# A change to a kernel

A Trainium2 kernel in raw Bass. Each change is traced through the code before it is run; then its result is given, and at the end why.

## The inputs

From the reference program:

~~~python
kernel_name = 'mk_seq_postln_d2_jaxref_r2_342a64'
~~~

The reference program's inputs, by name, type and shape:

~~~text
L0_attn_x: float32 [8, 1024, 512]
L0_attn_Wq: float32 [512, 128]
L0_attn_bq: float32 [128]
L0_attn_Wk: float32 [512, 128]
L0_attn_bk: float32 [128]
L0_attn_Wv: float32 [512, 128]
L0_attn_bv: float32 [128]
L0_attn_Wa: float32 [512, 1]
L0_attn_ba: float32 [1]
L0_attn_Wb: float32 [512, 1]
L0_attn_bb: float32 [1]
L0_attn_Wg: float32 [512, 128]
L0_attn_bg: float32 [128]
L0_attn_Wo: float32 [128, 512]
L0_attn_bo: float32 [512]
L0_ffn_qweights: int32 [6, 512, 512]
L0_ffn_scales: float32 [6, 512, 32]
L0_ffn_biases: float32 [6, 512]
L0_ffn_lora_a: float32 [6, 32, 512]
L0_ffn_lora_b: float32 [6, 512, 32]
L0_ffn_ln_gamma: float32 [3, 512]
L0_ffn_ln_beta: float32 [3, 512]
L1_attn_Wq: float32 [512, 512]
L1_attn_Wkv: float32 [512, 128]
L1_attn_Wk: float32 [128, 512]
L1_attn_Wv: float32 [128, 0]
L1_attn_Wo: float32 [512, 512]
L1_attn_q_g: float32 [32]
L1_attn_k_g: float32 [32]
L1_ffn_U1: float32 [512, 128]
L1_ffn_V1: float32 [128, 2048]
L1_ffn_b1: float32 [2048]
L1_ffn_U2: float32 [2048, 128]
L1_ffn_V2: float32 [128, 512]
L1_ffn_b2: float32 [512]
~~~

## The kernel

This version passes the check below. Parts that the changes do not touch are left out, as marked.

~~~python
import math
from contextlib import ExitStack
import concourse.bass as bass
from concourse import mybir
F32 = mybir.dt.float32
F32R = mybir.dt.float32r
I32 = mybir.dt.int32
U8 = mybir.dt.uint8
ALU = mybir.AluOpType
ACT = mybir.ActivationFunctionType
P = 128
LN_EPS = 1e-5
LO_ROW = 32
def wait(eng, sem, value):
    if isinstance(value, int) and value <= 0:
        return
    eng.wait_ge(sem, value)
def wait_apart(eng, sem, value, settled):
    if not isinstance(value, int):
        value = eng.to_reg(value)
    eng.wait_ge(*settled)
    eng.wait_ge(sem, value)
def as_f32(ap):
    return ap.bitcast(F32)
# ... lines 25 to 41 left out
        batches, _, dim = shape
        self.LAYERS, self.KT, self.R = w["lora_b"].shape[0], dim // P, 512
# ... lines 44 to 50 left out
        at = self.small_at = self.base + self.LAYERS * layer
# ... lines 52 to 65 left out
def delta_rule_and_weights(nc, x, w, consts, masks, x1, q, kept):
    batches, steps, dim = x.shape
    width = w["Wq"].shape[1]
    KT = dim // P
    GB = 4
    GROUPS = batches // GB
    CHUNKS = steps // P
# ... lines 73 to 77 left out
    QLAYERS, QKT, RANK = kept.LAYERS, kept.KT, q["lora_b"].shape[2]
# ... lines 79 to 81 left out
    EARLY = 4
    assert QKT == KT == 4 and QLAYERS == 6 and GROUPS == 2 and STACK <= P
    with nc.cleanup_on_exit(), ExitStack() as ctx:
        at_of = {}
        def lay(at, entries, limit=None):
# ... lines 87 to 98 left out
        gate, khat, bv, DT, A, qkA, qkT, XZ, S, x_in, x_res = ([None] * GROUPS for _ in range(11))
# ... lines 100 to 132 left out
        lb, lb3 = lay(at_of["qkv"], [("lb", [P, QLAYERS * KT, RANK], F32), ("lb3", [P, QLAYERS * KT, 3, RANK], F32R)], at_of["a_rest"])
        half = [STACK, EARLY, dim]
        la_early, lbT_early, la_st_early = lay(at_of["w_lo"], [("la_early", half, F32R), ("lbT_early", half, F32R), ("la_st_early", half, F32)], at_of["x_res0"])
        half = [STACK, QLAYERS - EARLY, dim]
        la_st_late, la_late, lbT_late = lay(at_of["qkT1"], [("la_st_late", half, F32), ("la_late", half, F32R), ("lbT_late", half, F32R)], at_of["qkA1"])
        def of_layer(early, late, l):
            return early[:, l, :] if l < EARLY else late[:, l - EARLY, :]
        A_LO = slice(RANK, 2 * RANK)
        def bank(name):
            return ctx.enter_context(nc.psum_tensor(f"delta_{name}", [P, 512], F32))
        p_tr = [bank("p_tr0"), bank("p_tr1")]
        p_pj = [bank("p_pj0"), bank("p_pj1")]
        p_small = bank("p_small")
        p_wide = bank("p_wide")
        p_pair = [bank("p_pair0"), bank("p_pair1")]
# ... lines 148 to 165 left out
        def T_ps_of(h, i):
            return from_two((p_small, p_tr[0])[h][:, :], 0, i)
        def in_two(bank, i):
            return bank.rearrange("p (n z b) -> p n z b", z=2, b=2 ** i)
        def every_second(columns, z):
            return columns.rearrange("p (n z) -> p n z", z=2)[:, :, z]
        Y_ps_of = [p_wide[:, 0:P], p_tr[1][:, 0:P]]
        X_ps_of = [p[:, 0:P] for p in p_pair]
        last_ps_of = [p[:, 0:P].rearrange("p (y n) -> p y n", y=2) for p in p_pair]
        p_ab_row = p_tr[0][0:2, :].rearrange("p (s n) -> p s n", s=GB)
        p_ab_parts = p_tr[0][0:LO_ROW + 2, :].rearrange("p (s n) -> p s n", s=GB)
        p_a0 = p_tr[1][:, 0:GB]
        p_ab = p_tr[0][:, 0:2 * GB].rearrange("p (s z) -> p s z", z=2)
        names = """consts_in mask_in w_ident w_in b_in bo_in res_done w_hi_done w_lo_done w_ab_zero w_ab_done ab_low_done ab_sum_done bank_written seeded filled
            xT_ps xT_hi_done xT_lo_done ab_ps ab_row_done abT_ps row_zero proj_ps sq_done floor_done proj_done ab_done rn_done kbv_done
            qkT_ps qkT_done abc_ps a_first_done scan_done qkA_done kk_ps MnT_done M_ps W0_done
            x_ident mask_f32_done mask_ps mask_done M_both_done Y_ps L_done Z_ps Z_done X_ps X_done inverse_ps inverse_done KS_ps bR_done U_ps UT_ps wU_done UT_done PT_ps PT_done
            S_ps S_done O_ps og_done ogT_ps ogT_hi_done ogT_lo_done attn_ps z_done stats_done mv_done
            veps_done rstd_done x1_done x1_out""".split()
        s_ = {n: sem(n) for n in names}
        prep_names = """scale_in unit_done small_in b_all_in lb_in la_early_in la_late_in x_first lb_hi_done lb_lo_done la_hi_done la_lo_done lbT_ps lbT_done
            dequant_done rows_used wT_ps W_hi_done W_lo_done""".split()
        w_ = {n: sem(f"weights_{n}") for n in prep_names}
# ... lines 189 to 194 left out
        def order(text):
            pieces = []
            for word in text.split():
                what, *i = word.rstrip("'").split(".")
                i = tuple(int(v) for v in i)
                pieces.append((what, i if len(i) > 1 else i[0], word.count("'")))
            return pieces
        ORDER = order("""
            bv.0' xT.0 xT.1 KS.0' proj.0 stats.0'' stats.1'' stats.2'' sq.0 copy.0 U.0' xT.2 proj.1 norm.0'' stats.3'' norm.1'' sq.1 copy.1 PT.0' xT.3 norm.2'' norm.3''
            S.0' O.0' ab.0 root.0 proj.2 sq.2 copy.2 ogT.0' decay.0 kh.0
            proj.3 sq.3 root.1 qkT.0 qkT.1 copy.3 attn.0' A.0 kh.1 kk.0 attn.1' MnT.0 qkT.2 qkT.3 qkA.0 z.0' M.0 W0.0 attn.2' z.1' kk.1 attn.3' MnT.1 M.1 W0.1
            Y.1.0 T.1.0 Y.1.1 T.1.1 X.1.0 X.1.1
            Y.2.0 T.2.0 Y.2.1 T.2.1 X.2.0 X.2.1
            Y.3.0 T.3.0 Y.3.1 T.3.1 X.3.0 X.3.1
            Y.4.0 T.4.0 Y.4.1 T.4.1 X.4.0 X.4.1
            Y.5.0 T.5.0 Y.5.1 T.5.1 X.5.0 X.5.1
# ... lines 211 to 256 stand in the diff
                    if what in pieces and behind < len(rounds):
                        pieces[what](*rounds[behind], i)
            preparation((0, 0))
            preparation((0, 1), (0, 0))
# ... lines 261 to 271 stand in the diff
            sp.dma_start(x_in[0][:, :, :], rows(x, 0, 0)).then_inc(x_in_dma[0], 16)
            sp.wait_ge(s_["w_in"], 16 * 7)
            sp.dma_start(mask[:, :, :], masks.rearrange("p (l n) -> p l n", l=LEVELS)).then_inc(s_["mask_in"], 16)
            for g in range(1, GROUPS):
                sp.dma_start(x_in[g][:, :, :], rows(x, 0, g)).then_inc(x_in_dma[g], 16)
            for g in range(GROUPS):
                sp.dma_start(x_res[g][:, :, :], rows(x, 0, g)).then_inc(x_res_dma[g], 16)
# ... lines 279 to 282 left out
            def store(c, g):
                wait(sp, s_["x1_done"], GB * (GROUPS * c + g + 1))
                sp.dma_start(rows(x1, c, g), z[:, :, :]).then_inc(s_["x1_out"], 16)
            def load(c, g):
                wait(sp, s_["xT_ps"], GB * (GROUPS * c + g - 1))
                sp.dma_start(x_in[g][:, :, :], rows(x, c, g)).then_inc(x_in_dma[g], 16)
            def load_residual(c, g):
                sp.dma_start(x_res[g][:, :, :], rows(x, c, g)).then_inc(x_res_dma[g], 16)
            with sp.Fori(0, CHUNKS - 2) as c:
                for g in range(GROUPS):
                    load(c + 1, g)
# ... lines 294 to 303 stand in the diff
                for i in range(3):
                    sp.dma_start(st[i * RANK:(i + 1) * RANK, :, :], q["lora_a"][layers].rearrange("l r d -> r l d")).then_inc(w_[arrived], 16)
            sp.wait_ge(s_["w_hi_done"], 2)
# ... lines 307 to 318 stand in the diff
            sp.wait_ge(s_["qkT_ps"], GB * GROUPS * CHUNKS)
            sp.wait_ge(s_["kbv_done"], 5 * GROUPS * CHUNKS)
            sp.dma_start(lb[:, :, :], q["lora_b"].rearrange("l (k p) r -> p (l k) r", p=P)).then_inc(w_["lb_in"], 16)
            store(CHUNKS - 1, 0)
            sp.wait_ge(s_["inverse_ps"], 2 * GROUPS * CHUNKS)
            for i, l in enumerate(kept.BIAS_LAYERS):
                sp.dma_start(kept.b_all[:, i, :], q["biases"][l:l + 1, :].to_broadcast([P, dim])).then_inc(w_["b_all_in"], 16)
            sp.wait_ge(s_["PT_ps"], GROUPS * CHUNKS)
            load_la(la_st_late, slice(EARLY, QLAYERS), "la_late_in")
            sp.wait_ge(w_["rows_used"], 1)
            load_rows(4)
            sp.wait_ge(s_["S_done"], GB * GROUPS * CHUNKS)
# ... lines 331 to 334 left out
            load_rows(5)
            store(CHUNKS - 1, 1)
# ... lines 337 to 339 left out
            sp.wait_ge(s_["x1_out"], 16 * GROUPS * CHUNKS)
        @block.gpsimd
        def _(pool):
# ... lines 343 to 356 left out
            def root(c, g, h):
# ... lines 358 to 361 left out
            def identity(c, g, h):
# ... lines 363 to 368 left out
            def kh(c, g, h):
# ... lines 370 to 373 left out
                nc.gpsimd.tensor_tensor(rnb[:, half], rn[:, half], ab[:, half, 1], ALU.mult).then_inc(s_["rn_done"], 1)
            def qkA_(c, g, _):
# ... lines 376 to 378 left out
                nc.gpsimd.tensor_tensor(
                    qkA[g][:, :, :, :], qkT[g][:, :, 0:2, :],
                    A[g][:, :, :].unsqueeze(2).to_broadcast([P, GB, 2, P]), ALU.mult).then_inc(s_["qkA_done"], 1)
            def stats_(c, g, s):
# ... lines 383 to 385 left out
                pool.wait_ge(s_["veps_done"], done)
                nc.gpsimd.tensor_tensor(rstd[:, s:s + 1], veps[:, s:s + 1], minus_half[:, s:s + 1], ALU.pow).then_inc(s_["rstd_done"], 1)
            def residual(s):
                def piece(c, g, _):
                    if s == 0:
                        pool.wait_ge(x_res_dma[g], 16 * c + 16)
# ... lines 392 to 398 stand in the diff
                act.dma_start(w_st[:, :, j * P:(j + 1) * P], w[name].rearrange("(k p) c -> p k c", p=P)).then_inc(s_["w_in"], 16)
            for j, name in enumerate(("Wa", "Wb")):
                act.dma_start(w_st[:, :, PROJ + j:PROJ + j + 1], w[name].rearrange("(k p) c -> p k c", p=P), allow_slow_non_contiguous=True).then_inc(s_["w_in"], 16)
            act.dma_start(wo_st[:, :], w["Wo"]).then_inc(s_["w_in"], 16)
            at = 0
            for name in ("bq", "bk", "bv", "bg"):
# ... lines 405 to 415 left out
            def seed(c, g, s):
                n = GROUPS * c + g
                if s < 2:
                    wait(act, s_["z_done"], GB * (n - 1) - 1 + s)
                else:
                    act.wait_ge(s_["proj_done"], GB * n + s - 1)
                nc.scalar.activation(p_pj[s % 2][:, :], b_all[:, :], ACT.Copy).then_inc(s_["seeded"], 1)
            def xT(c, g, s):
                act.wait_ge(s_["xT_ps"], GB * (GROUPS * c + g) + s + 1)
                nc.scalar.activation(xT_hi[:, s, :, :], tr4[s % 2], ACT.Copy).then_inc(s_["xT_hi_done"], 1)
                seed(c, g, s)
            def square(c, g, s):
# ... lines 428 to 430 left out
                nc.scalar.activation(sq[:, :], p_pj[s % 2][:, P:2 * P], ACT.Square,
                                     accum_out=ss[:, s:s + 1]).then_inc(s_["sq_done"], 1)
            def copy_(c, g, s):
                nc.scalar.activation(qkv[:, s, :], p_pj[s % 2][:, 0:3 * P], ACT.Copy)
                nc.scalar.activation(gate[g][:, s, :], p_pj[s % 2][:, 3 * P:4 * P], ACT.Sigmoid).then_inc(s_["proj_done"], 1)
# ... lines 436 to 441 left out
            def decay(c, g, _):
                act.wait_ge(s_["abT_ps"], GROUPS * c + g + 1)
                nc.scalar.activation(ab[:, :, :], p_ab, ACT.Copy).then_inc(s_["ab_done"], 1)
            def U(c, g, _):
# ... lines 446 to 451 left out
            def ogT(c, g, _):
# ... lines 453 to 461 left out
            def lb_hi(c, g, i):
                act.wait_ge(w_["lb_in"], 16)
                part = slice(2 * KT * i, 2 * KT * (i + 1))
                nc.scalar.activation(lb3[:, part, 0:2, :], lb[:, part, :].unsqueeze(2).to_broadcast([P, 2 * KT, 2, RANK]), ACT.Copy).then_inc(w_["lb_hi_done"], 1)
            def la_hi(c, g, l):
                act.wait_ge(w_["la_early_in" if l < EARLY else "la_late_in"], 48)
                nc.scalar.activation(of_layer(la_early, la_late, l), of_layer(la_st_early, la_st_late, l), ACT.Copy).then_inc(w_["la_hi_done"], 1)
            def lbT_(c, g, l):
                act.wait_ge(w_["lbT_ps"], l + 1)
                nc.scalar.activation(of_layer(lbT_early, lbT_late, l), ring_bank("lbT", l)[0:STACK, :], ACT.Copy).then_inc(w_["lbT_done"], 1)
# ... lines 472 to 476 left out
                      "lb_hi": lb_hi, "la_hi": la_hi, "lbT": lbT_, "tile": tile})
        @block.vector
        def _(dve):
            dve.wait_ge(s_["w_hi_done"], 2)
            nc.vector.tensor_tensor(w_lo[:, :, :], w_st[:, :, 0:PROJ], as_f32(w_hi[:, :, 0:PROJ]), ALU.subtract).then_inc(s_["w_lo_done"], 1)
            dve.wait_ge(s_["w_ab_zero"], 1)
            nc.vector.tensor_copy(w_ab[:, :, 0:2], w_st[:, :, PROJ:]).then_inc(s_["w_ab_done"], 1)
            nc.vector.tensor_tensor(w_ab[:, :, LO_ROW:], w_st[:, :, PROJ:], as_f32(w_hi[:, :, PROJ:]), ALU.subtract).then_inc(s_["w_ab_done"], 1)
            nc.vector.tensor_tensor(wo_lo[:, :], wo_st[:, :], as_f32(wo_hi[:, :]), ALU.subtract).then_inc(s_["w_lo_done"], 1)
            settled = (s_["filled"], FILLED)
            dve.wait_ge(*settled)
            def xT(c, g, s):
                dve.wait_ge(s_["xT_hi_done"], GB * (GROUPS * c + g) + s + 1)
                nc.vector.tensor_tensor(xT_lo[:, s, :, :], tr4[s % 2], as_f32(xT_hi[:, s, :, :]),
                                        ALU.subtract).then_inc(s_["xT_lo_done"], 1)
# ... lines 492 to 497 left out
            def root(c, g, h):
# ... lines 499 to 508 left out
            def kh(c, g, h):
# ... lines 510 to 521 left out
            def bv_(c, g, _):
                nc.vector.tensor_tensor(bv[g][:, :, :], qkv[:, :, 2 * P:3 * P], ab[:, :, 1:2].to_broadcast([P, GB, P]), ALU.mult).then_inc(s_["kbv_done"], 1)
# ... lines 524 to 548 left out
            def Y(c, g, at):
# ... lines 550 to 552 left out
            def X(c, g, at):
# ... lines 554 to 556 left out
            def inverse(c, g, h):
# ... lines 558 to 562 left out
            def KS(c, g, _):
# ... lines 564 to 566 left out
                nc.vector.tensor_tensor(bR[:, :, :], bv[g][:, :, :], wide, ALU.subtract).then_inc(s_["bR_done"], 1)
            def U(c, g, _):
                dve.wait_ge(s_["U_ps"], GROUPS * c + g + 1)
                nc.vector.tensor_tensor(wU[:, :, :], pair4[0], DT[g][:, :, P - 1:P].to_broadcast([P, GB, P]), ALU.mult).then_inc(s_["wU_done"], 1)
            def PT_(c, g, _):
                dve.wait_ge(s_["PT_ps"], GROUPS * c + g + 1)
                nc.vector.tensor_tensor(PT[:, :, :], wide, DT[g][:, :, :], ALU.mult).then_inc(s_["PT_done"], 1)
            def O(c, g, _):
# ... lines 575 to 577 left out
                for s in range(GB):
                    dve.wait_ge(s_["S_ps"], 2 * n + s // 2 + 1)
                    nc.vector.scalar_tensor_tensor(S[g][:, s, :, :], S[g][:, s, :, :], A[g][:, s, P - 1:P], pair[s // 2][:, s % 2, :, :],
                                                   ALU.mult, ALU.add).then_inc(s_["S_done"], 1)
            def ogT(c, g, _):
                dve.wait_ge(s_["ogT_hi_done"], GROUPS * c + g + 1)
                nc.vector.tensor_tensor(ogT_lo[:, :, :], small, as_f32(ogT_hi[:, :, :]), ALU.subtract).then_inc(s_["ogT_lo_done"], 1)
            def z_(c, g, s):
# ... lines 586 to 590 left out
                nc.vector.tensor_tensor(z[:, s, :], p_pj[s % 2][:, :], x_res[g][:, s, :], ALU.add).then_inc(s_["z_done"], 1)
            def stats_(c, g, s):
                n = GROUPS * c + g
                dve.wait_ge(s_["z_done"], GB * n + s + 1)
                nc.vector.bn_stats(stats[:, s, :], z[:, s, :]).then_inc(s_["stats_done"], 1)
                wait_apart(dve, s_["stats_done"], GB * n + s + 1, settled)
                nc.vector.bn_aggr(mv[:, s, :], stats[:, s, :]).then_inc(s_["mv_done"], 1)
            def norm(c, g, s):
                done = GB * (GROUPS * c + g) + s + 1
                dve.wait_ge(s_["mv_done"], done)
                dve.wait_ge(s_["rstd_done"], done)
                nc.vector.tensor_scalar(z[:, s, :], z[:, s, :], mv[:, s, 0:1], rstd[:, s:s + 1],
                                        ALU.subtract, ALU.mult).then_inc(s_["x1_done"], 1)
            def unit_(c, g, _):
                dve.wait_ge(w_["scale_in"], 16)
                nc.vector.tensor_scalar(scale[:, :, :, :], scale[:, :, :, :], 1.0 / QUANT_STEP, None, ALU.mult).then_inc(w_["unit_done"], 1)
                dve.wait_ge(w_["unit_done"], 1)
            def dequant(c, g, i):
                l, k = i
                dve.wait_ge(q_in[l], 16)
# ... lines 611 to 629 stand in the diff
            pe.wait_ge(s_["filled"], FILLED)
            mm = nc.tensor.matmul
            for i in range(2):
                mm(p_pj[i][:, :], ident, ident4[:, :, :].rearrange("p s n -> p (s n)"), start=True, stop=True).then_inc(s_["bank_written"], 1)
            def xT(c, g, s):
                n = GROUPS * c + g
                if s == 0:
# ... lines 637 to 641 left out
                last.then_inc(s_["xT_ps"], 1)
            def proj(c, g, s):
# ... lines 644 to 648 left out
                out, cols = p_pj[s % 2][:, :], slice(0, PROJ)
# ... lines 650 to 665 left out
            def decay(c, g, _):
                n = GROUPS * c + g
                settled = (s_["filled"], FILLED)
                if not (isinstance(n, int) and n == 0):
                    wait_apart(pe, s_["PT_done"], n, settled)
# ... lines 671 to 674 left out
                mm(p_wide[:, :], row_a[:, :], a_rest[:, :, :].rearrange("p s n -> p (s n)"), start=True, stop=True)
# ... lines 676 to 700 left out
            def M(c, g, h):
                n = GROUPS * c + g
                pe.wait_ge(s_["MnT_done"], 2 * n + h + 1)
                if h == 0:
                    pe.wait_ge(s_["scan_done"], 2 * n + 2)
                    wait(pe, s_["S_done"], GB * n)
# ... lines 707 to 720 left out
            def Y(c, g, at):
# ... lines 722 to 727 left out
            def X(c, g, at):
# ... lines 729 to 733 left out
            def inverse(c, g, h):
# ... lines 735 to 740 left out
            def KS(c, g, _):
                n = GROUPS * c + g
                pe.wait_ge(s_["qkA_done"], n + 1)
                wait(pe, s_["S_done"], GB * (n - 1))
                for s in range(GB):
                    last = mm(wide[:, s, :], qkA[g][:, s, 1, :], S[g][:, s, 1, :], start=True, stop=True)
                last.then_inc(s_["KS_ps"], 1)
            def U(c, g, _):
# ... lines 749 to 762 left out
            def O(c, g, _):
                n = GROUPS * c + g
                for s in range(GB):
                    mm(small[:, s, :], qkA[g][:, s, 0, :], S[g][:, s, 0, :], start=s == 0, stop=False, skip_group_check=True)
                pe.wait_ge(s_["PT_done"], n + 1)
                for s in range(GB):
                    last = mm(small[:, s, :], PT[:, s, :], khat[g][:, s, :], start=False, stop=s == GB - 1, skip_group_check=True)
# ... lines 770 to 778 left out
            def ogT(c, g, _):
                pe.wait_ge(s_["og_done"], GROUPS * c + g + 1)
                for s in range(GB):
                    last = nc.tensor.transpose(small[:, s, :], og[:, s, :], ident)
                last.then_inc(s_["ogT_ps"], 1)
            def attn(c, g, s):
                n = GROUPS * c + g
                pe.wait_ge(s_["ogT_lo_done"], n + 1)
                if s >= 2:
# ... lines 788 to 793 stand in the diff
                mm(out, ogT_lo[:, s, :], wo_hi[:, :], start=False, stop=True).then_inc(s_["attn_ps"], 1)
            def lbT_(c, g, l):
                if l == 0:
                    pe.wait_ge(w_["lb_lo_done"], 1)
                ring_free(pe, "lbT", l)
                for k in range(KT):
                    last = nc.tensor.transpose(ring_bank("lbT", l)[0:STACK, k * P:(k + 1) * P], as_f32(lb3[:, KT * l + k, :, :]).rearrange("p c r -> p (c r)"), ident)
                last.then_inc(w_["lbT_ps"], 1)
            def tile(c, g, i):
# ... lines 803 to 808 left out
                    last = mm(out[:, k * P:(k + 1) * P], rows_of[l % 4][:, k, j * P:(j + 1) * P], ident, start=k == 0, stop=False, is_transpose=True, skip_group_check=True)
                if j == KT - 1:
                    last.then_inc(w_["rows_used"], 1)
                if j == 0:
                    pe.wait_ge(w_["la_lo_done"], l + 1)
                    pe.wait_ge(w_["lbT_done"], l + 1)
                mm(out[:, :], of_layer(la_early, la_late, l)[:, j * P:(j + 1) * P], of_layer(lbT_early, lbT_late, l), start=False, stop=True,
# ... lines 816 to 822 stand in the diff
def quantised_and_low_rank_steps(nc, x1, w, x3, w_last, out, kept):
    batches, chunk_steps, dim = x1.shape
    KT = dim // P
    LAYERS = kept.LAYERS
    BLOCKS = LAYERS // 2
    R = kept.R
    RT = R // P
# ... lines 830 to 832 left out
    with nc.cleanup_on_exit(), ExitStack() as ctx:
        at = [kept.free_at]
# ... lines 835 to 856 left out
        stats = per_stream("stats", [P, RT, 6])
# ... lines 858 to 861 left out
        names = """seeded x_out xT_ps h_part h_hi_done h_lo_done h_biased lin_ps stats_done mv_done var_done
            rstd_done lin_read yT_ps gelu_done g_lo_done mlp_ps h_new z_ps z_done x3_done""".split()
        S = [{n: sem(f"{n}_{m}") for n in names} for m in range(STREAMS)]
# ... lines 865 to 867 left out
        ORDER = []
# ... lines 869 to 900 left out
        def moved(order, piece, after):
            order = [p for p in order if p != piece]
# ... lines 903 to 910 left out
        def run(eng, stages, order, closing):
            for what, m, b, i, behind in order:
                if not behind and what in stages:
                    stages[what](0, m, b, i)
            with eng.Fori(1, STEPS) as t:
                for what, m, b, i, behind in order:
                    if what in stages:
                        stages[what](t - behind, m, b, i)
            for word in closing.split():
                what, _, i = word.partition(".")
                i = int(i or 0)
                if what == "leave":
                    stages[what](STEPS - 1, 1, LAST, i)
                else:
                    stages[what](i)
        PRODUCTS = [piece for piece in ORDER if piece[0] in ("up", "down", "leave")]
        assert len(PRODUCTS) % len(lin) == 0
        lin_of = {piece[:4]: lin[n % len(lin)] for n, piece in enumerate(PRODUCTS)}
        def lin_free(eng, t, *piece):
            n = [p[:4] for p in PRODUCTS].index(piece) - len(lin)
            what, m, b, i, behind = PRODUCTS[n]
            t = t + PRODUCTS[n + len(lin)][4] - behind - (n < 0)
            signal, count = {"up": ("lin_read", RT * (BLOCKS * t + b) + i + 1),
                             "down": ("h_part", KT * ((BLOCKS - 1) * t + b) + i + 1),
                             "leave": ("z_done", RT * t + i + 1)}[what]
            wait(eng, S[m][signal], count)
# ... lines 937 to 943 left out
        SEED_AHEAD = 2
        ORDER_ACT = []
        for n, piece in enumerate(ORDER):
            if piece in PRODUCTS:
                what, m, b, i, behind = PRODUCTS[(PRODUCTS.index(piece) + SEED_AHEAD) % len(PRODUCTS)]
# ... lines 949 to 958 left out
        def _(sp):
            def load(t, m):
                sp.wait_ge(S[m]["z_ps"], RT * t)
                sp.dma_start(x_in[m][:, :, :], rows(x1, t, m)).then_inc(x_in_dma[m], 16)
            def load_residual(t, m):
                sp.wait_ge(S[m]["yT_ps"], KT * BLOCKS * (t + 1))
                sp.dma_start(y[m][:, :, :], rows(x1, t, m)).then_inc(y_in_dma[m], 16)
            def store(t, m):
                sp.wait_ge(S[m]["x3_done"], RT * t + RT)
                sp.dma_start(rows(x3, t, m), y[m][:, :, :]).then_inc(S[m]["x_out"], 16)
# ... lines 969 to 986 left out
        def _(pool):
            nc.gpsimd.memset(minus_half[:, :], -0.5).then_inc(filled, 1)
            mlp["fill"]()
            def scale_of(t, m, b, r, factor, add):
# ... lines 991 to 996 left out
                nc.gpsimd.tensor_tensor(rstd[m][:, c], var[m][:, c], minus_half[:, c], ALU.pow).then_inc(s["rstd_done"], 1)
# ... lines 998 to 1004 left out
        def _(act):
            def enter(t, m, b, k):
                s = S[m]
                act.wait_ge(s["xT_ps"], KT * t + k + 1)
# ... lines 1009 to 1022 left out
            def seed(t, m, b, r):
                lin_free(act, t, "up", m, b, r)
                nc.scalar.activation(lin_of["up", m, b, r][:, :], b_all[:, BIAS_LAYERS.index(2 * b), :], ACT.Copy).then_inc(S[m]["seeded"], 1)
# ... lines 1026 to 1035 left out
        def _(dve):
            dve.wait_ge(filled, 1)
            def split_h(t, m, at, k, src):
                s = S[m]
                dve.wait_ge(s["h_hi_done"], KT * (BLOCKS * t + at) + k + 1)
                nc.vector.tensor_tensor(h_lo[m][:, k, :], src, as_f32(h_hi[m][:, k, :]), ALU.subtract).then_inc(s["h_lo_done"], 1)
            def enter(t, m, b, k):
                split_h(t, m, 0, k, tr[k][:, :])
            def row_stats(t, m, b, r, src):
                s = S[m]
                n = RT * ((BLOCKS + 1) * t + b) + r
                nc.vector.bn_stats(stats[m][:, r, :], src).then_inc(s["stats_done"], 1)
                wait_apart(dve, s["stats_done"], n + 1, (filled, 1))
                nc.vector.bn_aggr(mv[m][:, r, :], stats[m][:, r, :]).then_inc(s["mv_done"], 1)
            def up(t, m, b, r):
# ... lines 1051 to 1055 left out
                for e in ([r - 1] if r else []) + ([r] if r == RT - 1 else []):
                    n = RT * ((BLOCKS + 1) * t + b) + e + 1
                    dve.wait_ge(s["mv_done"], n)
                    dve.wait_ge(s["rstd_done"], n)
                    nc.vector.tensor_scalar(y[m][:, e, :], lin_of["up", m, b, e][:, :], mv[m][:, e, 0:1], rstd[m][:, e:e + 1],
                                            ALU.subtract, ALU.mult).then_inc(s["lin_read"], 1)
            def turn(t, m, b, k):
# ... lines 1063 to 1065 left out
                nc.vector.tensor_tensor(g_lo[m][:, k, :], tr[k][:, :], as_f32(g_hi[m][:, k, :]), ALU.subtract).then_inc(s["g_lo_done"], 1)
            def down(t, m, b, k):
# ... lines 1068 to 1072 left out
                if b == 0:
                    dve.wait_ge(s["h_part"], n)
                    nc.vector.tensor_tensor(h(m, k), h(m, k), as_f32(h_lo[m][:, k, :]), ALU.add).then_inc(s["h_new"], 1)
# ... lines 1076 to 1079 left out
            def leave(t, m, b, r):
# ... lines 1081 to 1084 left out
                nc.vector.tensor_tensor(y[m][:, r, :], lin_of["leave", m, b, r][:, :], y[m][:, r, :], ALU.add).then_inc(s["z_done"], 1)
                dve.wait_ge(s["z_done"], RT * t + r + 1)
                row_stats(t, m, BLOCKS, r, y[m][:, r, :])
                for e in ([r - 1] if r else []) + ([r] if r == RT - 1 else []):
                    n = RT * ((BLOCKS + 1) * t + BLOCKS) + e + 1
                    dve.wait_ge(s["mv_done"], n)
                    dve.wait_ge(s["rstd_done"], n)
                    nc.vector.tensor_scalar(y[m][:, e, :], y[m][:, e, :], mv[m][:, e, 0:1], rstd[m][:, e:e + 1],
                                            ALU.subtract, ALU.mult).then_inc(s["x3_done"], 1)
# ... lines 1094 to 1098 left out
        def _(pe):
            mm = nc.tensor.matmul
            def enter(t, m, b, k):
# ... lines 1102 to 1110 left out
                last.then_inc(s["xT_ps"], 1)
# ... lines 1112 to 1186 left out
def low_rank_mlp(nc, sem_of, x3, w, out, kept, rows, tr, last_leaves, dead, at_of):
    batches, chunk_steps, dim = x3.shape
    KT = dim // P
# ... lines 1190 to 1192 left out
    RT = R // P
    STEPS = batches * chunk_steps // R
    LAG = 3
    RING = LAG + 1
# ... lines 1197 to 1230 left out
    eps, minus_half, stats, mv, veps, rstd = lay(at_of["free"], [
# ... lines 1232 to 1239 left out
    s_ = {n: sem(n) for n in names}
# ... lines 1241 to 1269 left out
    def sync(sp):
# ... lines 1271 to 1273 left out
        def load(t, i):
            sp.wait_ge(s_["xT_ps"], KT * (2 * t + i - 1))
            sp.dma_start(x_in[i][:, :, :], rows(x3, t, i)).then_inc(x_in_dma[i], 16)
        def done(t, i):
            sp.wait_ge(s_["x_done"], RT * (2 * t + i + 1))
        def store(t, i):
            sp.dma_start(rows(out, t, i), z[i][:, :, :]).then_inc(x_out[i], 16)
# ... lines 1281 to 1299 left out
    def gpsimd(pool):
        pool.wait_ge(*FILLED)
        def scale(t, i, r):
# ... lines 1303 to 1306 left out
            nc.gpsimd.tensor_tensor(rstd[:, r:r + 1], veps[:, r:r + 1], minus_half[:, r:r + 1], ALU.pow).then_inc(s_["rstd_done"], 1)
        def residual(t, i):
            pool.wait_ge(x_res_dma[i], 16 * t + 16)
            for r in range(RT):
                nc.gpsimd.tensor_tensor(x_res[i][:, r, :], x_res[i][:, r, :], b2_all[:, :], ALU.add).then_inc(s_["res_done"], 1)
        def leave(t, i):
            for r in range(RT):
                scale(t, i, r)
            for r in range(RT):
                wait_apart(pool, s_["rstd_done"], RT * (2 * t + i) + r + 1, FILLED)
                nc.gpsimd.tensor_scalar(z[i][:, r, :], z[i][:, r, :], mv[:, r, 0:1], rstd[:, r:r + 1],
                                        ALU.subtract, ALU.mult).then_inc(s_["x_done"], 1)
# ... lines 1319 to 1326 left out
    def scalar(act):
# ... lines 1328 to 1330 left out
        def enter(u, k):
            act.wait_ge(s_["xT_ps"], KT * u + k + 1)
# ... lines 1333 to 1339 left out
        def step(t, i, first, last):
            u = 2 * t + i
            for f in range(FT):
# ... lines 1343 to 1346 left out
                if not first or f >= RING:
                    act.wait_ge(s_["g_used"], n - RING + 1)
# ... lines 1349 to 1360 left out
    def vector(dve):
        def low_part(n, i):
            dve.wait_ge(s_["w_hi_done"], HI_ORDER.index(n) + 1)
# ... lines 1364 to 1368 left out
            nc.vector.tensor_tensor(w_lo[n][at], w_st[n][at], as_f32(w_hi[n][at]), ALU.subtract).then_inc(s_[f"{n}_lo"], 1)
        def enter(u, k):
            dve.wait_ge(s_["xT_hi_done"], KT * u + k + 1)
            nc.vector.tensor_tensor(xT_lo[:, k, :], p_io[k % 2][:, :], as_f32(xT_hi[:, k, :]), ALU.subtract).then_inc(s_["xT_lo_done"], 1)
        def enter_p(u, i):
            dve.wait_ge(s_["p_hi_done"], u + 1)
            nc.vector.tensor_tensor(p_lo[i][:, :], p_p[:, :], as_f32(p_hi[i][:, :]), ALU.subtract).then_inc(s_["p_lo_done"], 1)
        def leave_q(u, i):
            dve.wait_ge(s_["q_hi_done"], u + 1)
            nc.vector.tensor_tensor(q_lo[:, :], p_q[i][:, :], as_f32(q_hi[:, :]), ALU.subtract).then_inc(s_["q_lo_done"], 1)
        def leave(t, i, r):
# ... lines 1380 to 1385 left out
            nc.vector.tensor_tensor(z[i][:, r, :], p_io[r % 2][:, :], x_res[i][:, r, :], ALU.add).then_inc(s_["z_done"], 1)
            dve.wait_ge(s_["z_done"], n)
            if r == 0:
                wait(dve, s_["x_done"], RT * u)
            nc.vector.bn_stats(stats[:, r, :], z[i][:, r, :]).then_inc(s_["stats_done"], 1)
            wait_apart(dve, s_["stats_done"], n, FILLED)
            nc.vector.bn_aggr(mv[:, r, :], stats[:, r, :]).then_inc(s_["mv_done"], 1)
        def step(t, i, first, last):
            u = 2 * t + i
            for f in range(FT):
# ... lines 1396 to 1399 left out
                nc.vector.tensor_tensor(g_lo[:, at, :], p_h[at][:, :], as_f32(g_hi[:, at, :]), ALU.subtract).then_inc(s_["g_lo_done"], 1)
# ... lines 1401 to 1411 left out
        def all_steps():
# ... lines 1413 to 1417 left out
            for r in range(RT):
                n = RT * (STEPS - 1) + r + 1
                dve.wait_ge(s_["mv_done"], n)
                dve.wait_ge(s_["rstd_done"], n)
                nc.vector.tensor_scalar(z[1][:, r, :], z[1][:, r, :], mv[:, r, 0:1], rstd[:, r:r + 1],
                                        ALU.subtract, ALU.mult).then_inc(s_["x_done"], 1)
        return {"xT": lambda k: enter(0, k), "P": lambda _: enter_p(0, 0), **{n: lambda i, n=n: low_part(n, i) for n in ("U1", "V1", "U2")}}, all_steps
    def tensor(pe):
# ... lines 1426 to 1430 left out
        def enter(t, i, k):
# ... lines 1432 to 1439 left out
            else:
                wait(pe, s_["z_done"], RT * (u - 1) - 1 + k)
            for r in range(RT):
                last = nc.tensor.transpose(p_io[k % 2][:, r * P:(r + 1) * P], x_in[i][:, r, k * P:(k + 1) * P], ident)
            last.then_inc(s_["xT_ps"], 1)
# ... lines 1445 to 1449 left out
        def q_part(u, i, e):
# ... lines 1451 to 1453 left out
            thrice(p_q[i][:, :], (w_hi["U2"][:, e, :], w_lo["U2"][:, e, :]), (g_hi[:, e % RING, :], g_lo[:, e % RING, :]), e == 0, e == FT - 1).then_inc(s_["g_used"], 1)
        def leave(u, r):
# ... lines 1456 to 1458 left out
            if r >= 2:
                pe.wait_ge(s_["z_done"], RT * u + r - 1)
            span = slice(r * P, (r + 1) * P)
            thrice(p_io[r % 2][:, :], (q_hi[:, span], q_lo[:, span]), (w_hi["V2"][:, :], w_lo["V2"][:, :]), True, True).then_inc(s_["z_ps"], 1)
        def step(t, i, first, last):
            u = 2 * t + i
            pe.wait_ge(s_["p_lo_done"], u + 1)
            for f in range(FT):
                cols = slice(f * P, (f + 1) * P)
                if not first or f >= RING:
                    pe.wait_ge(s_["g_lo_done"], FT * u + f - RING + 1)
# ... lines 1470 to 1476 left out
                thrice(p_h[f % RING][:, :], (w_hi["V1"][:, cols], w_lo["V1"][:, cols]), (p_hi[i][:, :], p_lo[i][:, :]), True, True).then_inc(s_["h_ps"], 1)
# ... lines 1478 to 1533 left out
~~~

## The check

Each version is built for the chip and then run in the instruction-level simulator with its race detector on. The run must end, and the outputs must be finite and agree with the reference within bounds. A version can fail by a data race, a semaphore race, a deadlock, NaN or inf, wrong values, a read of memory that it has not written, or a refusal by the build. The simulator fills memory that was never written with NaN and refuses most reads of bytes that still belong to an earlier tile.

## Change 1, to the kernel above

~~~diff
--- before.py
+++ after.py
@@ -211,46 +211,72 @@
             Y.6.0 T.6.0 Y.6.1 T.6.1 inverse.0 z.2' inverse.1 z.3'""")
         def dequants(*tiles):
             return [("dequant", tile, 0) for tile in tiles]
-        MORE = {("KS", 0, 1): [("unit", 0, 0)] + dequants((0, 0), (0, 1), (0, 2)),
-                ("xT", 3, 0): dequants((0, 3), (1, 0), (1, 1)),
-                ("ab", 0, 0): dequants((1, 2), (1, 3), (2, 0), (2, 1), (2, 2), (2, 3))}
-        for i in range(EARLY):
-            MORE["X", (i + 2, 1), 0] = [("la_hi", i, 0)]
-        for i in range(3):
-            MORE["Y", (i + 4, 0), 0] = [("lb_hi", i, 0)]
-        MORE["kh", 1, 0] = [("bv", 0, 0)]
-        for i in range(2):
-            MORE["X", (i + 2, 0), 0] = [("stats", i, 1)]
-            MORE["X", (i + 2, 1), 0] += [("norm", i, 1)]
-        MORE["z", 3, 1] = [("stats", 2, 1), ("stats", 3, 1), ("norm", 2, 1), ("norm", 3, 1)]
-        ORDER_LAST = []
-        for piece in ORDER:
-            ORDER_LAST += [piece] + MORE.get(piece, [])
+        def with_more(more):
+            order = []
+            for piece in ORDER:
+                order += [piece] + more.get(piece, [])
+            return order
+        ORDER_PREVIOUS = with_more({
+            ("norm", 1, 2): [("unit", 0, 0)] + dequants((0, 0)),
+            ("norm", 3, 2): dequants((0, 1)),
+            ("kh", 0, 0): dequants((0, 2), (0, 3))})
+        ORDER_LAST = with_more({
+            ("norm", 1, 2): dequants((1, 0)),
+            ("norm", 3, 2): dequants((1, 1)),
+            ("kh", 0, 0): dequants((1, 2), (1, 3)),
+            ("kh", 1, 0): [("bv", 0, 0)],
+            ("X", (1, 1), 0): dequants((2, 0)),
+            ("X", (2, 0), 0): [("stats", 0, 1), ("la_hi", 0, 0), ("la_lo", 0, 0)],
+            ("X", (2, 1), 0): dequants((2, 1)),
+            ("X", (3, 0), 0): [("norm", 0, 1), ("la_hi", 1, 0)],
+            ("X", (3, 1), 0): [("stats", 1, 1), ("la_lo", 1, 0), ("lb_hi", 0, 0), ("lb_hi", 1, 0)],
+            ("X", (4, 0), 0): dequants((2, 2)) + [("lb_hi", 2, 0), ("lb_lo", 0, 0)],
+            ("X", (4, 1), 0): [("norm", 1, 1), ("la_hi", 2, 0), ("la_lo", 2, 0)],
+            ("X", (5, 0), 0): dequants((2, 3)) + [("la_hi", 3, 0), ("la_lo", 3, 0)],
+            ("X", (5, 1), 0): dequants((3, 0)),
+            ("inverse", 0, 0): [("KS", 0, 0)]})
         def tail(text):
+            units = ((CHUNKS - 1, 1), (CHUNKS - 1, 0))
             order = []
             for word in text.split():
-                what, *i = word.split(".")
+                what, *i = word.rstrip("'").split(".")
                 i = tuple(int(v) for v in i)
-                order.append((what, i if len(i) > 1 else i[0] if i else 0, 1))
+                order.append((what, i if len(i) > 1 else i[0] if i else 0, units[word.count("'")]))
             return order
         TAIL = tail("""
-            lb_lo KS lbT.0 lbT.1 la_lo.0 la_lo.1 U tile.0.0 PT dequant.3.0 tile.0.1 low.0.0 S dequant.3.1 low.0.1 tile.0.2 O low.0.2 tile.0.3
-            ogT low.0.3 lbT.2 lbT.3 attn.0 tile.1.0 attn.1 z.0 stats.0 low.1.0 tile.1.1 attn.2 z.1 stats.1 norm.0 low.1.1 tile.1.2 attn.3 z.2 stats.2 norm.1 la_lo.2
-            low.1.2 tile.1.3 z.3 stats.3 norm.2 la_lo.3 low.1.3 tile.2.0 norm.3 la_hi.4 la_hi.5 dequant.3.2 low.2.0 tile.2.1 dequant.3.3 low.2.1 tile.2.2
-            dequant.4.0 low.2.2 tile.2.3 dequant.4.1 low.2.3 lbT.4 lbT.5 tile.3.0 la_lo.4 dequant.4.2 low.3.0 tile.3.1 la_lo.5 dequant.4.3 low.3.1 tile.3.2
-            dequant.5.0 low.3.2 tile.3.3 dequant.5.1 low.3.3 tile.4.0 dequant.5.2 low.4.0 tile.4.1 dequant.5.3 low.4.1 tile.4.2 low.4.2 tile.4.3 low.4.3
+            stats.2' lbT.0 stats.3' lbT.1 U tile.0.0 norm.2' norm.3' lbT.2 PT low.0.0 tile.0.1 S low.0.1 tile.0.2 O low.0.2 tile.0.3 lbT.3 low.0.3
+            ogT dequant.3.1 tile.1.0 low.1.0 attn.0 tile.1.1 attn.1 z.0 stats.0 low.1.1 tile.1.2 z.1 attn.2 low.1.2 stats.1 norm.0 tile.1.3 attn.3 z.2 low.1.3
+            tile.2.0 stats.2 norm.1 z.3 low.2.0 tile.2.1 stats.3 norm.2 low.2.1 tile.2.2 la_hi.4 la_lo.4 dequant.3.2 norm.3 low.2.2 tile.2.3 la_hi.5 la_lo.5
+            dequant.3.3 lbT.4 low.2.3 tile.3.0 dequant.4.0 lbT.5 low.3.0 tile.3.1 dequant.4.1 low.3.1 tile.3.2 dequant.4.2 low.3.2 tile.3.3 dequant.4.3 low.3.3
+            tile.4.0 dequant.5.0 low.4.0 tile.4.1 dequant.5.1 low.4.1 tile.4.2 dequant.5.2 low.4.2 tile.4.3 dequant.5.3 low.4.3
             tile.5.0 low.5.0 tile.5.1 low.5.1 tile.5.2 low.5.2 tile.5.3 low.5.3 whole_banks""")
         RING = [piece[:2] for piece in TAIL if piece[0] in ("lbT", "tile")]
+        EARLY_PIECES = len([piece for piece in TAIL[:TAIL.index(("ogT", 0, (CHUNKS - 1, 1)))] if piece[0] in ("lbT", "tile")])
+        EARLY_BANKS = (p_tr[0], p_tr[1], p_pj[0], p_pj[1])
+        LATE_BANKS = (p_tr[0], p_tr[1], p_wide, p_pair[0])
+        RING_BANK = [EARLY_BANKS[n % 4] if n < EARLY_PIECES else LATE_BANKS[(n - EARLY_PIECES) % 4] for n in range(len(RING))]
         def ring_bank(*piece):
-            return p_tr[RING.index(piece) % 2]
+            return RING_BANK[RING.index(piece)]
+        def ring_read(eng, bank, pieces):
+            for n in reversed(range(pieces)):
+                if RING_BANK[n] is bank:
+                    what, i = RING[n]
+                    if what == "lbT":
+                        eng.wait_ge(w_["lbT_done"], i + 1)
+                    else:
+                        eng.wait_ge(w_["W_lo_done"], KT * i[0] + i[1] + 1)
+                    return True
+            return False
         def ring_free(eng, *piece):
-            n = RING.index(piece) - 2
-            if n >= 0:
-                what, i = RING[n]
-                if what == "lbT":
-                    eng.wait_ge(w_["lbT_done"], i + 1)
-                else:
-                    eng.wait_ge(w_["W_lo_done"], KT * i[0] + i[1] + 1)
+            n = RING.index(piece)
+            bank = RING_BANK[n]
+            if not ring_read(eng, bank, n):
+                if bank is p_wide:
+                    eng.wait_ge(s_["PT_done"], GROUPS * CHUNKS)
+                elif bank is p_pair[0]:
+                    eng.wait_ge(s_["S_done"], GB * GROUPS * CHUNKS)
+                elif bank is not p_tr[0] and bank is not p_tr[1]:
+                    eng.wait_ge(s_["z_done"], GB * (GROUPS * CHUNKS - 1))
         def run(eng, pieces):
             def preparation(*rounds, order=ORDER):
                 for what, i, behind in order:
@@ -261,11 +287,11 @@
             with eng.Fori(1, CHUNKS - 1) as c:
                 preparation((c, 0), (c - 1, 1), (c - 1, 0))
                 preparation((c, 1), (c, 0), (c - 1, 1))
-            preparation((CHUNKS - 1, 0), (CHUNKS - 2, 1), (CHUNKS - 2, 0))
+            preparation((CHUNKS - 1, 0), (CHUNKS - 2, 1), (CHUNKS - 2, 0), order=ORDER_PREVIOUS)
             preparation((CHUNKS - 1, 1), (CHUNKS - 1, 0), (CHUNKS - 2, 1), order=ORDER_LAST)
-            for what, i, _ in TAIL:
+            for what, i, unit in TAIL:
                 if what in pieces:
-                    pieces[what](CHUNKS - 1, 1, i)
+                    pieces[what](*unit, i)
         @block.sync
         def _(sp):
             sp.dma_start(ident4[:, :, :], consts[:, 0:GB * P].rearrange("p (s n) -> p s n", s=GB)).then_inc(s_["consts_in"], 16)
@@ -294,10 +320,6 @@
                 for g in range(GROUPS):
                     store(c, g)
                     load_residual(c + 1, g)
-            for g in range(GROUPS):
-                load(CHUNKS - 1, g)
-            store(CHUNKS - 2, 0)
-            load_residual(CHUNKS - 1, 0)
             def load_rows(l):
                 sp.dma_start(rows_of[l % 4][:, :, :].bitcast(I32), q["qweights"][l].rearrange("(k p) d -> p k d", p=P)).then_inc(q_in[l], 16)
             def load_la(st, layers, arrived):
@@ -307,12 +329,16 @@
             sp.wait_ge(s_["w_lo_done"], 2)
             sp.wait_ge(s_["w_ab_done"], 2)
             load_rows(0)
+            for g in range(GROUPS):
+                load(CHUNKS - 1, g)
             sp.wait_ge(s_["xT_ps"], GB * (GROUPS * CHUNKS - 1))
             load_rows(1)
+            store(CHUNKS - 2, 0)
+            load_residual(CHUNKS - 1, 0)
+            sp.wait_ge(s_["xT_ps"], GB * GROUPS * CHUNKS)
+            load_rows(2)
             store(CHUNKS - 2, 1)
             load_residual(CHUNKS - 1, 1)
-            sp.wait_ge(s_["xT_ps"], GB * GROUPS * CHUNKS)
-            load_rows(2)
             sp.wait_ge(s_["proj_ps"], GB * GROUPS * CHUNKS)
             load_rows(3)
             load_la(la_st_early, slice(0, EARLY), "la_early_in")
@@ -392,7 +418,19 @@
                     nc.gpsimd.tensor_tensor(x_res[g][:, s, :], x_res[g][:, s, :], bo_all[:, :], ALU.add).then_inc(s_["res_done"], 1)
                 return piece
             pool.wait_ge(s_["bo_in"], 16)
-            run(pool, {"KS": residual(0), "U": residual(1), "PT": residual(2), "S": residual(3), "xT": identity, "root": root, "kh": kh, "qkA": qkA_, "stats": stats_})
+            def lb_lo(c, g, _):
+                pool.wait_ge(w_["lb_hi_done"], 3)
+                nc.gpsimd.tensor_tensor(lb3[:, :, 2, :], lb[:, :, :], as_f32(lb3[:, :, 0, :]), ALU.subtract).then_inc(w_["lb_lo_done"], 1)
+            def la_lo(c, g, l):
+                pool.wait_ge(w_["la_hi_done"], l + 1)
+                if l >= 2:
+                    pool.wait_ge(w_["lb_lo_done"], 1)
+                pool.wait_ge(s_["rstd_done"], GB * (GROUPS * CHUNKS - 2) + min(l + 1, 2) if l < EARLY else GB * GROUPS * CHUNKS)
+                la = of_layer(la_early, la_late, l)[A_LO, :]
+                nc.gpsimd.tensor_tensor(la, of_layer(la_st_early, la_st_late, l)[A_LO, :], as_f32(la), ALU.subtract).then_inc(w_["la_lo_done"], 1)
+                pool.wait_ge(w_["la_lo_done"], l + 1)
+            run(pool, {"KS": residual(0), "U": residual(1), "PT": residual(2), "S": residual(3), "xT": identity, "root": root, "kh": kh, "qkA": qkA_, "stats": stats_,
+                       "lb_lo": lb_lo, "la_lo": la_lo})
         @block.scalar
         def _(act):
             for j, name in enumerate(("Wq", "Wk", "Wv", "Wg")):
@@ -611,19 +649,12 @@
                 tile = rows_of[l % 4][:, k, :].rearrange("p (g n) -> p g n", g=QGROUPS)
                 nc.vector.scalar_tensor_tensor(tile, tile.bitcast(I32), QUANT_STEP, scale[:, l, k, :].unsqueeze(2).to_broadcast([P, QGROUPS, dim // QGROUPS]),
                                                ALU.subtract, ALU.mult).then_inc(w_["dequant_done"], 1)
-            def lb_lo(c, g, _):
-                dve.wait_ge(w_["lb_hi_done"], 3)
-                nc.vector.tensor_tensor(lb3[:, :, 2, :], lb[:, :, :], as_f32(lb3[:, :, 0, :]), ALU.subtract).then_inc(w_["lb_lo_done"], 1)
-            def la_lo(c, g, l):
-                dve.wait_ge(w_["la_hi_done"], l + 1)
-                la = of_layer(la_early, la_late, l)[A_LO, :]
-                nc.vector.tensor_tensor(la, of_layer(la_st_early, la_st_late, l)[A_LO, :], as_f32(la), ALU.subtract).then_inc(w_["la_lo_done"], 1)
             def low(c, g, i):
                 l, j = i
                 dve.wait_ge(w_["W_hi_done"], KT * l + j + 1)
                 nc.vector.tensor_tensor(kept.W_lo[l][:, j, :], ring_bank("tile", i)[:, :], as_f32(kept.W_hi[l][:, j, :]), ALU.subtract).then_inc(w_["W_lo_done"], 1)
             run(dve, {"xT": xT, "ab": ab_, "root": root, "decay": decay, "kh": kh, "A": A_, "bv": bv_, "MnT": MnT_, "W0": X0, "Y": Y, "X": X, "inverse": inverse, "KS": KS, "U": U, "PT": PT_, "O": O,
-                      "ogT": ogT, "z": z_, "stats": stats_, "norm": norm, "unit": unit_, "dequant": dequant, "lb_lo": lb_lo, "la_lo": la_lo, "low": low})
+                      "ogT": ogT, "z": z_, "stats": stats_, "norm": norm, "unit": unit_, "dequant": dequant, "low": low})
         @block.tensor
         def _(pe):
             pe.wait_ge(s_["consts_in"], 16)
@@ -788,6 +819,8 @@
                     pe.wait_ge(s_["z_done"], GB * n + s - 1)
                 elif not isinstance(n, int) or n < GROUPS * CHUNKS - 1:
                     pe.wait_ge(s_["proj_done"], GB * n + GB + s + 3)
+                else:
+                    ring_read(pe, p_pj[s % 2], EARLY_PIECES)
                 out = p_pj[s % 2][:, :]
                 mm(out, ogT_hi[:, s, :], wo_hi[:, :], start=True, stop=False)
                 mm(out, ogT_hi[:, s, :], wo_lo[:, :], start=False, stop=False)
@@ -816,7 +849,7 @@
                    skip_group_check=True).then_inc(w_["wT_ps"], 1)
             def whole_banks(c, g, _):
                 pe.wait_ge(s_["S_done"], GB * (GROUPS * c + g + 1))
-                for out in (p_small, p_wide, *p_pair):
+                for out in (p_small, p_pair[1]):
                     mm(out[:, :], la_late[:, 0, 0:P], lbT_late[:, 0, :], start=True, stop=True)
             run(pe, {"xT": xT, "ab": ab_, "proj": proj, "decay": decay, "qkT": qkT_, "kk": kk, "M": M, "Y": Y, "T": T, "X": X, "inverse": inverse,
                      "KS": KS, "U": U, "PT": PT_, "S": S_, "O": O, "ogT": ogT, "attn": attn, "lbT": lbT_, "tile": tile, "whole_banks": whole_banks})
~~~

### Trace

1. Hunks in order.
 - `with_more` builds `ORDER_PREVIOUS` and `ORDER_LAST`. The dequants spread over two rounds. `la_hi`, `la_lo`, `lb_hi`, `lb_lo` enter the X rounds, and `KS` follows `inverse.0`.
 - `tail` now carries a unit, and `stats.2'`, `stats.3'`, `norm.2'`, `norm.3'` move into it.
 - The ring grows from two banks to four: p_tr and p_pj for the early pieces, then p_tr, p_wide, p_pair[0].
 - On sp, `load_rows(0)` comes before the last `load`s, and `store(CHUNKS - 2, ·)` and `load_residual` move later.
 - `lb_lo` and `la_lo` go from DVE to Pool with new waits.
 - `attn` of the last unit calls `ring_read`, and `whole_banks` drops to p_small and p_pair[1].

2. Completeness of the lists. Stats and norm of unit (C-1,0): 0 and 1 in `ORDER_LAST`, 2 and 3 primed in `TAIL`, in rising order. Dequants run (0,0) to (0,3), (1,0) to (1,3), (2,0) to (3,0), then 3.1 to 5.3: 24 in rising order. `tile.3.0` follows dequant.3.3, `tile.4.0` follows 4.3, and `tile.5.0` follows 5.3. The keys match: `norm.1''` parses to ("norm", 1, 2). `TAIL.index(("ogT", 0, (CHUNKS - 1, 1)))` matches the tuple built for "ogT".

3. Early ring. Pieces before ogT: lbT.0, lbT.1, tile.0.0, lbT.2, tile.0.1, tile.0.2, tile.0.3, lbT.3, so `EARLY_PIECES` is 8. Banks are tr0, tr1, pj0, pj1, tr0, tr1, pj0, pj1. Could pj0 still be in use when tile.0.0 writes it? Its last user is attn.2' of the previous unit, read by z.2'. `eng.wait_ge(s_["z_done"], GB * (GROUPS * CHUNKS - 1))` is the count after z.3', so both pj banks are read out. The last ACT `seed` belongs to xT.3 of the last unit, consumed by proj before that attn. tile.0.3 waits `W_lo_done` 1, and low.0.0 stands earlier in DVE's list. lbT.3 waits `lbT_done` 3.

4. The last attn. s=0 on pj0: the highest early index is 6, tile.0.3, so the wait is `W_lo_done` 4, and low.0.3 precedes ogT on DVE. s=1 on pj1: index 7, lbT.3, `lbT_done` 4. s=2 and 3 keep the z_done wait. A low part follows its ACT high part through W_hi_done, so both readers are covered.

5. Late ring. Index 8 is tile.1.0 on tr0 (waits W_lo_done 2), 9 is tile.1.1 on tr1 (waits 3), 10 is tile.1.2 on p_wide, and 11 is tile.1.3 on p_pair[0]. p_wide's last reader is PT on DVE, closed by `PT_done` at GROUPS * CHUNKS. p_pair[0]'s last reader is the S update, closed by `S_done` at its full count. Middle trip: lbT.4 is index 16 on tr0, after tile.2.0, waiting W_lo_done 9, with low.2.0 earlier on DVE. lbT.5 is index 18 on p_wide and waits for low.2.2, also earlier. No cycle appears.

6. `whole_banks` no longer fills p_wide and p_pair[0], but tiles write all 512 columns on 128 partitions there. p_small's last reader is ogT_lo, already awaited by attn.

7. sp order. Could `load_rows(0)` overwrite live bytes, now without the later waits? It follows w_hi_done 2, w_lo_done 2 and w_ab_done 2, exactly the consumers of the staged weights. The layout of `rows_of` is left out. Rows 1 and 2 keep their xT_ps waits and row 3 keeps proj_ps. `load(CHUNKS - 1, 1)` waits for xT_ps of all GROUPS*(C-1) units, so its x_in is consumed. `store(C-2,0)` waits x1_done from norm.3'' in round (C-1,0), and the earlier sp waits need only that round's xT. load_residual(C-1,0) is then issued before Pool needs it for KS.0' in the next round. The residual for g=1 is issued after norm.3'' of the last round, well before the early KS. DVE's dequant (0,0) needs only q_in[0] and the scale. No loop is found.

8. Pool pieces. la_lo.0 waits `la_hi_done` 1 and rstd_done GB*(GC-2)+1, and stats.0' stands just before it at X.2.0. la_lo.1 wants +2, and stats.1' precedes it. la_lo.2 wants lb_lo_done 1; lb_lo stands at X.4.0 and la_lo.2 at X.4.1. lb_lo wants lb_hi_done 3, and the three lb_hi stand earlier or at the same place. la_lo.4 wants rstd_done at GB*GC, and tail stats.3 is earlier. ACT's la_hi.0 needs la_early_in, issued after proj_ps. lb_in needs kbv_done, closed by `bv` after kh.1. No Pool wait refers to a later Pool piece.

9. Legality. Both Pool subtractions use SBUF only, with inputs and output on the same partitions (RANK to 2*RANK for la). The Trainium skill's GPSIMD page bars PSUM, which neither touches. Its warning that cores do not order each other matters where a Pool read crosses partitions; these do not, and completion waits were added. la and lb3 are written by ACT before the counted waits, and PE waits for la_lo_done and lb_lo_done.

10. Early KS. PE writes p_wide after T.6.0. The reader of Y_ps_of[0] is DVE's L, which inverse consumes; inverse names p_pair through last_ps_of, and its body is left out. DVE writes bR after U.0' saw U_ps of the previous unit. Whether bR overlaps a buffer that inverse.1 reads depends on unseen layout lines.

11. lb3's bytes are now filled by X.4.0 instead of partly at Y.6.0 and in the tail. lb_hi.1 and lb_hi.2 move forward past later Y and X pieces. The old order already wrote lb_hi.0 at Y.4.0, and sp already loaded lb after kbv_done. Other tenants between qkv and a_rest are left out, so a residual risk stays.

12. la_late. la_hi.4 now precedes norm.3. ACT reaches it after tile.2.2, whose product follows the PE wait on full S_done at tile.1.3, so qkT1-side readers in U and PT are finished. The DMA still waits on PT_ps. store(C-1,0) needs norm.3', which needs only U and the Pool stats, and tail z.0 follows it. rows_used 1 comes from tile.0.3, before dequant.4.0.

13. Weighing. The riskiest new access is tile.0.0 writing p_pj[0], closed by the z_done wait, with the return to attn closed by `ring_read(pe, p_pj[s % 2], EARLY_PIECES)`. The early KS and early lb3 writes rest partly on unseen layout, where a data race would be the likeliest failure. No printed line shows a fault, so the forecast is a pass.

Verdict before the run: it passes the check (chance of passing: 79 in 100).

### Result

The version passed the check.

## Why change 1 passed

A near version failed with a data race:

~~~text
RaceCondition: Serialization hazard (Pool instruction with Q7 core 2 reading SBUF partitions 32-47 then Pool instruction with Q7 core 0 reading SBUF partitions 32-47): the earlier instruction is Pool instruction #306 and engine Pool is only synchronized with Pool instructions through #305 when the current instruction issues; two Q7 cores both reading, or both writing, the same 16 SBUF partitions at the same time can corrupt data and hang the Pool engine (seen on trn2 hardware). Make the Pool engine wait for the earlier instruction's completion before it issues the current one.
Earlier instruction:
[cut]
~~~

From that version to this one:

~~~diff
--- before.py
+++ after.py
@@ -424,6 +424,10 @@
             def la_lo(c, g, l):
                 pool.wait_ge(w_["la_hi_done"], l + 1)
+                if l >= 2:
+                    pool.wait_ge(w_["lb_lo_done"], 1)
+                pool.wait_ge(s_["rstd_done"], GB * (GROUPS * CHUNKS - 2) + min(l + 1, 2) if l < EARLY else GB * GROUPS * CHUNKS)
                 la = of_layer(la_early, la_late, l)[A_LO, :]
                 nc.gpsimd.tensor_tensor(la, of_layer(la_st_early, la_st_late, l)[A_LO, :], as_f32(la), ALU.subtract).then_inc(w_["la_lo_done"], 1)
+                pool.wait_ge(w_["la_lo_done"], l + 1)
             run(pool, {"KS": residual(0), "U": residual(1), "PT": residual(2), "S": residual(3), "xT": identity, "root": root, "kh": kh, "qkA": qkA_, "stats": stats_,
                        "lb_lo": lb_lo, "la_lo": la_lo})
~~~

The place most likely to break is `la_lo`, moved from DVE to Pool. Its operands are sliced by `A_LO = slice(RANK, 2 * RANK)`, so they start above partition 0, and Pool cores are counted from an operand's start partition. A full-height Pool operand gives partitions 32-47 to core 2. The message's core 0 on 32-47 fits `la_lo`, with its slice starting at 32.

The rule comes from the message: two Q7 cores may not both read, or both write, the same 16 partitions at once, so Pool must wait for the earlier instruction's completion. Queue order does not give this.

The near version kept only `pool.wait_ge(w_["la_hi_done"], l + 1)`, an ACT signal. Its pair is not named. Likely #306 is the `ALU.pow` of `stats.0'`: the `veps_done` wait just before it would explain synchronization through #305, and `la_lo.0` comes next.

The added waits cover each neighbour:
- The `rstd_done` wait covers the `pow` before layers 0, 1 and 4.
- `lb_lo_done` covers `lb_lo` before layer 2.
- The closing `pool.wait_ge(w_["la_lo_done"], l + 1)` covers whatever follows each `la_lo`, including the next layer.

Before the change `la_lo` ran on DVE, so this pair did not exist. Removing one of these waits alone was not run.

The trace in hindsight. The forecast was right. Step 8 matched the added Pool waits to earlier Pool pieces, but it treated the waits only as possible deadlocks.

Step 9 is false in "matters where a Pool read crosses partitions; these do not". `la_lo` starts at `RANK` while its Pool neighbours start at 0, so different cores touch the same partitions and the waits are required. "completion waits were added" is true, but it was not tied to this hazard.

The ring indices, banks and semaphore counts of steps 3 to 5 recount correctly. Steps 7, 10 and 11 rested on left-out layout or bodies. The pass settles for the simulator their doubts about `rows_of`, `bR` and `lb3`; it says nothing about the chip.

To carry over. When an operation whose operands start above partition 0 moves to Pool, check the Pool instructions before and after it for shared 16-partition blocks served by different cores, and find a wait on completion between each such pair.
